# A change to a kernel

A Trainium2 kernel in raw Bass. Each change is traced through the code before it is run; then its result is given, and at the end why.

## The inputs

The reference program's inputs, by name, type and shape:

~~~text
x: float32 [16, 512, 256]
adj: float32 [512, 512]
L0_gnn_Wq: float32 [256, 256]
L0_gnn_Wk: float32 [256, 256]
L0_gnn_Wv: float32 [256, 256]
L1_gnn_weight: float32 [256, 256]
L1_gnn_bias: float32 [256]
L2_gnn_w3_w: float32 [256, 512]
L2_gnn_w3_b: float32 [256]
L2_gnn_u3_w: float32 [256, 256]
L2_gnn_u3_b: float32 [256]
L2_gnn_w4_w: float32 [256, 512]
L2_gnn_w4_b: float32 [256]
L2_gnn_w5_w: float32 [256, 512]
L2_gnn_w5_b: float32 [256]
L2_gnn_u5_w: float32 [256, 256]
L2_gnn_u5_b: float32 [256]
L3_gnn_Wq: float32 [256, 256]
L3_gnn_bq: float32 [256]
L3_gnn_Wk: float32 [256, 256]
L3_gnn_bk: float32 [256]
L3_gnn_Wv: float32 [256, 256]
L3_gnn_bv: float32 [256]
L3_gnn_Wo: float32 [256, 256]
L3_gnn_bo: float32 [256]
~~~

## The kernel

This version passes the check below. Parts that the changes do not touch are left out, as marked.

~~~python
import numpy as np
from contextlib import ExitStack
import concourse.bass as bass
from concourse import mybir
F32 = mybir.dt.float32
F32R = mybir.dt.float32r
ALU = mybir.AluOpType
ACT = mybir.ActivationFunctionType
AX = mybir.AxisListType
P = 128
LANES = 2
STEPS = 3
HEADS = 8
EPS = 1e-5
NEG = 1.0e9
def gnn_stack(nc, x, adj, wq0, wk0, wv0, w1, b1, w3, bw3, u3, bu3, w4, bw4, w5, bw5, u5, bu5,
              wq, bq, wk, bk, wv, bv, wo, bo, out):
    B, N, D = x.shape
    NT = N // P
    DT = D // P
    ITERS = B // LANES
    HD = D // HEADS
    PAIRS = HEADS // 2
    HEADJOBS = LANES * HEADS
    QT = NT * HEADJOBS
    UNIT = 2 * DT * N
    LT = (NT - 1) * HEADJOBS
    RING = 3 * NT
# ... lines 29 to 31 left out
    with ExitStack() as ctx:
        def sb(name, shape, dt=F32):
            return ctx.enter_context(nc.sbuf_tensor(name, shape, dt))
        def sem(name):
            return ctx.enter_context(nc.semaphore(name))
        def sems(name, n=LANES):
            return [sem(f"{name}{k}") for k in range(n)]
# ... lines 39 to 42 left out
        W = {n: sb(f"W_{n}", [P, 2, DT, D], F32R) for n in wnames}
# ... lines 44 to 47 left out
        crow = sb("crow", [P, D])
# ... lines 49 to 56 left out
        xn = sb("xn", [P, LANES, NT, D])
# ... lines 58 to 68 left out
        ra = sb("ra", [P, 11 * UNIT - N], F32R)
        pt_whole = sb("pt_whole", [P, N])
        def fview(word, a, b):
            return fa[:, word:word + a * b].rearrange("p (a b) -> p a b", a=a)
        def rview(unit, a, b, units=1):
            return ra[:, unit * UNIT:(unit + units) * UNIT].rearrange("p (s a b) -> p s a b", a=a, b=b)
        def f32(v):
            return v.bitcast(F32)
        H, L = 0, 1
        XNS = [rview(0, NT, D), rview(1, NT, D)]
        HTS = [rview(2, DT, N), rview(3, DT, N)]
        AB = [rview(4, DT, N), rview(5, DT, N)]
        RELH = [ra[:, (2 + l) * UNIT:(3 + l) * UNIT].rearrange("p (a b) -> p a b", a=NT) for l in range(2)]
        RELL = [ra[:, (4 + l) * UNIT:(5 + l) * UNIT].rearrange("p (a b) -> p a b", a=NT) for l in range(2)]
        STK = rview(0, 2, N, units=2)
        SRC = [rview(2, 4, N, units=2), rview(4, 4, N, units=2)]
        VP = ra[:, 6 * UNIT:8 * UNIT].rearrange("p (a e c) -> p a e c", e=2, c=P)
        X3T = rview(8, DT, N)
        PT = ra[:, 9 * UNIT:].rearrange("p (s b) -> p s b", b=N)
        REL = [fview(0, NT, N), fview(NT * N, NT, N)]
        XS = [fview(0, NT, D), fview(NT * N, NT, D)]
        hT = [fview(0, DT, N), fview(DT * N, DT, N)]
        tr, tz, thv = [fview((2 + k) * DT * N, DT, N) for k in range(3)]
        SC = fview(0, RING, N)
        XIN = [fview(2 * NT * N + l * NT * D, NT, D) for l in range(LANES)]
        assert (HEADJOBS - 2) % 3 == 2
        ps = ctx.enter_context(nc.psum_tensor("ps", [P, 8, N], F32))
        def pair(b):
            return ps[:, b:b + 2, :]
        Y = (6, 4)
        QK = ((2, 3, 4, 5), (4, 5, 6, 7))
        def natural(b):
            return ps[:, b:b + 2, :].rearrange("p b (t d) -> p (b t) d", d=D)
        adj_in = sem("adj_loaded"); w0_in = sem("layer_0_weights_loaded"); w2_in = sem("layer_2_weights_loaded")
        w3_in = sem("other_weights_loaded"); c_dve = sem("dve_chain")
        VIA_PSUM = ["g0", "wv0", "w4", "wd", "w5", "u3", "u5"]
        WT_BANK = [4, 5, 6, 7, 0, 1, 2]
        DIRECT = ["w1", "wk", "wv", "wo", "wq"]
        s_act = sem("setup_act"); s_dve = sem("setup_dve"); s_pe = sem("setup_pe"); s_pool = sem("setup_pool")
        NW, ND = len(VIA_PSUM), len(DIRECT)
# ... lines 109 to 120 left out
        u_ps = sems("u_ps"); u_h = sems("u_h"); u_l = sems("u_l"); o_ps = sems("o_ps")
        ln_v = sems("ln_var"); ln_r = sems("ln_rstd")
        x1s_f = sems("x1_scaled"); x1_r = sems("x1_ready"); x1s_h = sems("x1s_h"); x1s_l = sems("x1s_l"); xb_r = sems("x1_plus_bias")
        t_ps = sems("t_ps"); t_h = sems("t_h"); t_l = sems("t_l"); o1_ps = sems("o1_ps")
        x2_r = sems("x2_ready")
# ... lines 126 to 134 left out
        vv_ps = sems("v_ps"); vv_h = sems("v_h"); vv_l = sems("v_l")
# ... lines 136 to 142 left out
        CHAIN = 48 + 8
        W3_LOADS = 4 + 8 + 7 + 2
        gates = {"dve": sem("dve_gate"), "pool": sem("pool_gate"), "sp": sem("sp_gate")}
        def settle(eng, who):
            eng.sem_inc(gates[who], 1)
# ... lines 148 to 156 left out
        def _(sp):
            def rows(ap):
                return ap.rearrange("(t p) d -> p t d", p=P)
            sp.dma_start(adj_n[:, :, :], rows(adj)).then_inc(adj_in, 16)
            for group, loads in ((w0_in, ((stk0, wk0), (stq0, wq0), (stv0, wv0))),
                                 (w2_in, ((st4, w4), (st3, w3), (st5, w5), (stu3, u3), (stu5, u5))),
                                 (w3_in, ((stq, wq), (st1, w1), (stkk, wk), (stvv, wv)))):
                for dst, src in loads:
                    sp.dma_start(dst, rows(src)).then_inc(group, 16)
            wo_rows = wo.rearrange("(j e p) d -> e p j d", e=2, p=HD)
            bv_rows = bv.rearrange("(j e p) -> e p j", e=2, p=HD)
# ... lines 168 to 180 left out
            with sp.Fori(0, ITERS) as it:
                for n in range(HEADJOBS):
# ... lines 183 to 192 left out
                    if n == HEADS + 5:
                        sp.wait_ge(x4_r[0], it + 1)
                        settle(sp, "sp")
                        sp.dma_start(ov[0][it], xn[:, 0, :, :]).then_inc(out_done[0], 16)
                sp.wait_ge(x4_r[1], it + 1)
                settle(sp, "sp")
                sp.dma_start(ov[1][it], xn[:, 1, :, :]).then_inc(out_done[1], 16)
            for l in range(LANES):
                sp.wait_ge(out_done[l], 16 * (ITERS + 1))
        @block.gpsimd
        def _(gp):
            nc.gpsimd.memset(ident[:, :], 0.0).then_inc(s_pool, 1)
            nc.gpsimd.memset(mhalf[:, 0:4], -0.5).then_inc(s_pool, 1)
            nc.gpsimd.memset(mhalf[:, 4:8], -1.0).then_inc(s_pool, 1)
            nc.gpsimd.memset(ones1[:, :], 1.0).then_inc(s_pool, 1)
            gp.wait_ge(s_pool, consts + 4)
            nc.gpsimd.affine_select(out=ident[:, :], in_=ident[:, :], compare_op=ALU.not_equal, fill=1.0,
                                    base=0, pattern=[[-1, P]], channel_multiplier=1).then_inc(s_pool, 1)
            gp.wait_ge(s_dve, deg + 1)
            nc.gpsimd.tensor_tensor(dtmp[:, 2, :], dtmp[:, 1, :], mhalf[:, 0:NT], ALU.pow).then_inc(s_pool, 1)
            def load_x(l, i, k):
                settle(gp, "pool")
                gp.dma_start(XIN[l], xv[l][i]).then_inc(x_in[l], 16)
            def split_x(l, k):
                gp.wait_ge(x_in[l], 16 * k + 16)
                settle(gp, "pool")
                nc.gpsimd.tensor_scalar(XNS[l][:, H], XIN[l], 1.0, 1.0, ALU.mult, ALU.mult).then_inc(xs_h[l], 1)
                gp.wait_ge(xs_h[l], k + 1)
                nc.gpsimd.tensor_tensor(XNS[l][:, L], XIN[l], f32(XNS[l][:, H]), ALU.subtract).then_inc(xs_l[l], 1)
            gp.wait_ge(s_pe, wt_ps + 2)
            for l in range(LANES):
                load_x(l, 0, 0)
            for l in range(LANES):
                split_x(l, 0)
            gp.wait_ge(w3_in, 16 * W3_LOADS)
            nc.gpsimd.tensor_scalar(stq, stq, float(HD) ** -0.5, 1.0, ALU.mult, ALU.mult).then_inc(s_pool, 1)
            for k, name in enumerate(DIRECT):
                gp.wait_ge(s_act, wd_h + k + 1)
                nc.gpsimd.tensor_tensor((Wo if name == "wo" else W[name])[:, L], direct[name],
                                        f32((Wo if name == "wo" else W[name])[:, H]), ALU.subtract).then_inc(s_pool, 1)
            gp.wait_ge(s_pool, wd_l + ND)
            gp.wait_ge(s_pe, crow_ps + 1)
            nc.gpsimd.tensor_scalar(mask[:, :, :], adj_n[:, :, :], -1.0, NEG, ALU.add, ALU.mult).then_inc(s_pool, 1)
            nc.gpsimd.memset(f32(ra[:, 6 * UNIT:8 * UNIT]), 0.0).then_inc(s_pool, 1)
            gp.wait_ge(s_dve, biases + 1)
            with gp.Fori(0, ITERS) as it:
                def rstd_of(l, k):
                    gp.wait_ge(ln_v[l], it * 4 + (k + 1))
                    nc.gpsimd.tensor_tensor(rstd[:, l, :], veps[:, l, :], mhalf[:, 0:NT],
                                            ALU.pow).then_inc(ln_r[l], 1)
                def squares(l):
                    gp.wait_ge(sq_f[l], it + 1)
                    for t in range(1, NT):
                        nc.gpsimd.tensor_tensor(REL[l][:, 0], REL[l][:, 0], REL[l][:, t],
                                                ALU.add).then_inc(sq_s[l], 1)
                        if t < NT - 1:
                            gp.wait_ge(sq_s[l], it * (NT - 1) + t)
                def rnorm_of(l):
                    gp.wait_ge(ssq_c[l], it + 1)
                    nc.gpsimd.tensor_tensor(rnorm[:, l, :], ssq[:, l, :], mhalf[:, 0:NT],
                                            ALU.pow).then_inc(rn_r[l], 1)
                def add_row(l, row, signal):
                    for t in range(NT):
                        ins = nc.gpsimd.tensor_tensor(xn[:, l, t], xn[:, l, t], row[:, :], ALU.add)
                    ins.then_inc(signal[l], 1)
                squares(0)
                rnorm_of(0)
                squares(1)
                rstd_of(0, 0)
                rnorm_of(1)
                gp.wait_ge(x1_r[0], it + 1)
                add_row(0, b1row, xb_r)
                rstd_of(1, 0)
                gp.wait_ge(x1_r[1], it + 1)
                add_row(1, b1row, xb_r)
                rstd_of(0, 1)
                rstd_of(1, 1)
                rstd_of(0, 2)
                rstd_of(1, 2)
                for l in range(LANES):
                    gp.wait_ge(x3_ps[l], it + 1)
                    add_row(l, crow, xc_r)
                for n in range(HEADJOBS):
                    for c in range(0, NT, 2):
                        gp.wait_ge(ex, it * QT + (n * NT + c + 2))
                        s0 = (n % 3) * NT + c
                        nc.gpsimd.tensor_tensor(rsum[:, s0:s0 + 2], esum[:, s0:s0 + 2], mhalf[:, 4:6],
                                                ALU.pow).then_inc(rs_r, 1)
                        gp.wait_ge(rs_r, it * (QT // 2) + ((n * NT + c) // 2 + 1))
                        settle(gp, "pool")
                        for t in range(2):
                            nc.gpsimd.tensor_scalar(SC[:, s0 + t], SC[:, s0 + t], rsum[:, s0 + t:s0 + t + 1], 1.0,
                                                    ALU.mult, ALU.mult).then_inc(nrm, 1)
                    if n == HEADS + 3:
                        rstd_of(0, 3)
                gp.wait_ge(pt_ps, it * QT + (QT - NT))
                for l in range(LANES):
                    load_x(l, (it + 1) % ITERS, it + 1)
                gp.wait_ge(sc_ps, it * QT + QT)
                for l in range(LANES):
                    split_x(l, it + 1)
                rstd_of(1, 3)
        @block.scalar
        def _(act):
            def copy(dst, src):
                return nc.scalar.copy(dst, src)
            def xT_hi(l, k):
                act.wait_ge(xT_ps[l], k + 1)
                copy(HTS[l][:, H], pair(4 * l)).then_inc(xT_h[l], 1)
            def y_hi(l, k):
                act.wait_ge(y_ps[l], k + 1)
                copy(AB[l][:, H], pair(Y[l])).then_inc(y_h[l], 1)
            for t in range(NT):
                act.wait_ge(s_pe, adjT_ps + t + 1)
# ... lines 307 to 315 left out
            for name in DIRECT:
                if name == "wq":
                    act.wait_ge(s_pool, wq_s + 1)
                copy((Wo if name == "wo" else W[name])[:, H], direct[name]).then_inc(s_act, 1)
            for l in range(LANES):
                y_hi(l, 0)
            act.wait_ge(s_dve, biases + 1)
            act.sem_inc(z_t, 1)
            act.sem_inc(v_t, 1)
            with act.Fori(0, ITERS) as it:
                v = it + 1
                def hi(dst, src, ready, signal, value=None):
                    act.wait_ge(ready, v if value is None else value)
                    copy(dst, src).then_inc(signal, 1)
                def rel_hi(l):
                    for c in range(2):
                        t = slice(2 * c, 2 * c + 2)
                        hi(RELH[l][:, t], REL[l][:, t], rel_f[l], rel_h[l], it * 2 + (c + 1))
                def square(l):
                    act.wait_ge(rel_l[l], v)
                    nc.scalar.activation(REL[l][:, :, :], REL[l][:, :, :], ACT.Square).then_inc(sq_f[l], 1)
                rel_hi(0)
                square(0)
                rel_hi(1)
                hi(AB[0][:, H], pair(0), u_ps[0], u_h[0], it * 2 + 2)
                square(1)
                hi(AB[1][:, H], pair(4), u_ps[1], u_h[1], it * 2 + 2)
                hi(XNS[0][:, H], XS[0], x1s_f[0], x1s_h[0])
                hi(AB[0][:, H], pair(0), t_ps[0], t_h[0])
                hi(XNS[1][:, H], XS[1], x1s_f[1], x1s_h[1])
                hi(AB[1][:, H], pair(4), t_ps[1], t_h[1])
                hi(XNS[0][:, H], xn[:, 0], x2_r[0], xn_h[0])
                hi(HTS[0][:, H], pair(0), hT_ps[0], hT_h[0])
                for j in range(STEPS):
                    for l in range(LANES):
                        m = it * 6 + (j * 2 + l + 1)
                        o = 1 - l
# ... lines 353 to 377 left out
                def qk_hi(l, i):
                    d, k = i // 2, i % 2
                    act.wait_ge(qk_ps[l], it * 4 + (i + 1))
                    nc.scalar.activation(SRC[l][:, d, 2 * k], ps[:, QK[l][i]], ACT.Identity,
                                         bias=cols[:, (BQ, BK)[k], d:d + 1]).then_inc(qk_h[l], 1)
                def v_hi(l, b):
                    act.wait_ge(s_pool, vp_zero + 1)
                    act.wait_ge(vv_ps[l], v)
                    src = natural(b).rearrange("p t (j e c) -> p (t j) e c", e=2, c=HD)
                    copy(VP[:, :, 0, 0:HD], src[:, :, 0])
                    copy(VP[:, :, 1, 2 * HD:3 * HD], src[:, :, 1]).then_inc(vv_h[l], 1)
                for i in range(4):
                    qk_hi(0, i)
                for n in range(-2, HEADJOBS + 1):
                    def prob_hi(q):
                        if 0 <= n < HEADJOBS:
                            if n > 0:
                                act.wait_ge(pv, it * QT + ((n - 1) * NT + q + 1))
                            hi(PT[:, 2 * q + H] if q < NT - 1 else pt_whole[:, :], ps[:, 4 + q], pt_ps, pt_h, it * QT + (n * NT + q + 1))
                    def exponentials(q):
                        if n + 2 < HEADJOBS:
                            g = ((n + 2) * NT + q) % RING
                            act.wait_ge(ttr, it * QT + ((n + 2) * NT + q + 1 + 2))
                            nc.scalar.activation(SC[:, g], SC[:, g], ACT.Exp, bias=nmax[:, g:g + 1], scale=-1.0,
                                                 accum_out=esum[:, g:g + 1]).then_inc(ex, 1)
                    prob_hi(0)
                    prob_hi(1)
                    exponentials(0)
                    if n == -1:
                        hi(X3T[:, H], pair(6), x3_ps[1], x3_h[1])
                    prob_hi(2)
                    exponentials(1)
                    if n == -2:
                        v_hi(0, 2)
                    exponentials(2)
                    exponentials(3)
                    prob_hi(3)
                    if n == -1:
                        for i in range(4):
                            qk_hi(1, i)
                    if n == HEADS:
                        v_hi(1, 0)
                for l in range(LANES):
# ... lines 421 to 424 left out
        def _(dve):
            TT, STT, TS = nc.vector.tensor_tensor, nc.vector.scalar_tensor_tensor, nc.vector.tensor_scalar
            steps = [0]
            def prep(ins):
                steps[0] += 1
                ins.then_inc(c_dve, 1)
            def settled():
                dve.wait_ge(c_dve, steps[0])
            def xT_lo(l, k):
                dve.wait_ge(xT_h[l], k + 1)
                TT(HTS[l][:, L], pair(4 * l), f32(HTS[l][:, H]), ALU.subtract).then_inc(xT_l[l], 1)
            def y_lo(l, k):
                dve.wait_ge(y_h[l], k + 1)
                TT(AB[l][:, L], pair(Y[l]), f32(AB[l][:, H]), ALU.subtract).then_inc(y_l[l], 1)
            dve.wait_ge(adj_in, 16)
            prep(nc.vector.reduce_sum(dtmp[:, 0, :], adj_n[:, :, :], AX.X))
            settled()
            TS(dtmp[:, 1, :], dtmp[:, 0, :], 1.2e-38, None, ALU.max).then_inc(s_dve, 1)
            for t in range(NT):
                dve.wait_ge(s_act, adjT_h + t + 1)
# ... lines 445 to 450 left out
            TT(st3[:, :, 0:D], st3[:, :, 0:D], st4[:, :, 0:D], ALU.subtract).then_inc(s_dve, 1)
            TT(st5[:, :, 0:D], st5[:, :, 0:D], st5[:, :, D:2 * D], ALU.add).then_inc(s_dve, 1)
            TS(stu5, stu5, 0.5, None, ALU.mult).then_inc(s_dve, 1)
            dve.wait_ge(s_pool, deg_r + 1)
            prep(TS(dtmp[:, 0, :], dtmp[:, 0, :], 0.0, None, ALU.is_gt))
# ... lines 456 to 461 left out
            dve.wait_ge(s_act, lo_sum + 1)
            TS(inexact[:, 1:2], inexact[:, 0:1], 0.0, None, ALU.not_equal).then_inc(s_dve, 1)
            for l in range(LANES):
                xT_lo(l, 0)
# ... lines 466 to 475 left out
            settled()
            TS(bvb[:, :, :], bvb[:, :, :], 0.5, None, ALU.mult).then_inc(s_dve, 1)
            prep(TS(cols[:, BZ, :], cols[:, BZ, :], 0.5, None, ALU.mult))
            prep(TS(cols[:, BR, :], cols[:, BR, :], 0.5, None, ALU.mult))
            settled()
            y_lo(0, 0)
            dve.wait_ge(s_pe, crow_ps + 1)
            TT(crow[:, :], crow[:, :], ps[:, 3, 0:D], ALU.add).then_inc(s_dve, 1)
            y_lo(1, 0)
            for _ in range(2):
                dve.sem_inc(ttr, 1)
            with dve.Fori(0, ITERS) as it:
                v = it + 1
                done = [0]
                def link(ins):
                    done[0] += 1
                    ins.then_inc(c_dve, 1)
                    dve.wait_ge(c_dve, it * CHAIN + (steps[0] + done[0]))
                def lo(dst, src, hi, wait_sem, value, signal):
                    dve.wait_ge(wait_sem, value)
                    TT(dst, src, f32(hi), ALU.subtract).then_inc(signal, 1)
                def statistics(l):
                    for t in range(NT):
                        ins = nc.vector.bn_stats(stats[:, l, t, :], xn[:, l, t, :])
                    link(ins)
                    settle(dve, "dve")
                    for t in range(NT):
                        ins = nc.vector.bn_aggr(mv[:, l, t, :], stats[:, l, t, :])
                    link(ins)
                    TS(veps[:, l, :], mv[:, l, :, 1], EPS, None, ALU.add).then_inc(ln_v[l], 1)
                def normalize(l, k, signal):
                    dve.wait_ge(ln_r[l], it * 4 + (k + 1))
                    if k == 0:
                        link(TT(rsd[:, l, :], rstd[:, l, :], dinv[:, :], ALU.mult))
                        for t in range(NT):
                            ins = TS(XS[l][:, t], xn[:, l, t], mv[:, l, t, 0:1], rsd[:, l, t:t + 1],
                                     ALU.subtract, ALU.mult)
                        ins.then_inc(x1s_f[l], 1)
                    for t in range(NT):
                        ins = TS(xn[:, l, t], xn[:, l, t], mv[:, l, t, 0:1], rstd[:, l, t:t + 1],
                                 ALU.subtract, ALU.mult)
                    ins.then_inc(signal[l], 1)
                def residual(l, b, scale, x):
                    for t in range(NT):
                        ins = STT(xn[:, l, t], natural(b)[:, t], scale[:, t:t + 1], x[:, t],
                                  ALU.mult, ALU.add)
                    link(ins)
                def rel_of(l):
                    dve.wait_ge(s_ps[l], v)
                    for c in range(2):
                        t = slice(2 * c, 2 * c + 2)
                        TT(REL[l][:, t], pair(4 * l + 2 * c), adj_n[:, t], ALU.mult).then_inc(rel_f[l], 1)
                    for c in range(2):
                        t = slice(2 * c, 2 * c + 2)
                        dve.wait_ge(rel_h[l], it * 2 + (c + 1))
                        ins = TT(RELL[l][:, t], REL[l][:, t], f32(RELH[l][:, t]), ALU.subtract)
                    ins.then_inc(rel_l[l], 1)
                def after_layer_0(l):
                    dve.wait_ge(ssq_ps[l], v)
                    nc.vector.tensor_copy(ssq[:, l, :], ps[:, 4 * l, 0:NT]).then_inc(ssq_c[l], 1)
                    dve.wait_ge(rn_r[l], v)
                    dve.wait_ge(o_ps[l], v)
                    dve.wait_ge(out_done[l], it * 16 + 16)
                    dve.wait_ge(s_pool, wd_l + ND)
                    residual(l, 4 * l + 2, rnorm[:, l], XIN[l])
                    statistics(l)
                def after_layer_1(l):
                    dve.wait_ge(o1_ps[l], v)
                    dve.wait_ge(xb_r[l], v)
                    residual(l, 4 * l + 2, dinv, xn[:, l])
                    statistics(l)
                    normalize(l, 1, x2_r)
                def enter_layer_2(l, b):
                    dve.wait_ge(hT_h[l], it * 3 + 1)
                    nc.vector.tensor_copy(hT[l], pair(b)).then_inc(h_f[l], 1)
                    TT(HTS[l][:, L], pair(b), f32(HTS[l][:, H]), ALU.subtract).then_inc(hT_l[l], 1)
                rel_of(0)
                rel_of(1)
                lo(AB[0][:, L], pair(0), AB[0][:, H], u_h[0], v, u_l[0])
                after_layer_0(0)
                lo(AB[1][:, L], pair(4), AB[1][:, H], u_h[1], v, u_l[1])
                normalize(0, 0, x1_r)
                lo(XNS[0][:, L], XS[0], XNS[0][:, H], x1s_h[0], v, x1s_l[0])
                after_layer_0(1)
                lo(AB[0][:, L], pair(0), AB[0][:, H], t_h[0], v, t_l[0])
                normalize(1, 0, x1_r)
                lo(XNS[1][:, L], XS[1], XNS[1][:, H], x1s_h[1], v, x1s_l[1])
                after_layer_1(0)
                lo(AB[1][:, L], pair(4), AB[1][:, H], t_h[1], v, t_l[1])
                lo(XNS[0][:, L], xn[:, 0], XNS[0][:, H], xn_h[0], it * 3 + 1, xn_l[0])
                enter_layer_2(0, 0)
                after_layer_1(1)
                def after_layer_2(l, count):
                    dve.wait_ge(tp_ps[l], count)
                    link(TT(xn[:, l], natural(6), xn[:, l], ALU.add))
                    statistics(l)
                def qk_lo(l, i):
                    d, k = i // 2, i % 2
                    dve.wait_ge(qk_h[l], it * 4 + (i + 1))
                    STT(SRC[l][:, d, 2 * k + L], ps[:, QK[l][i]], cols[:, (BQ, BK)[k], d:d + 1],
                        f32(SRC[l][:, d, 2 * k]), ALU.add, ALU.subtract).then_inc(qk_l[l], 1)
                for j in range(STEPS):
                    for l in range(LANES):
                        m = it * 6 + (j * 2 + l + 1)
                        o = 1 - l
                        last = l == 1 and j == STEPS - 1
                        lo(AB[0][:, L], pair(0), AB[0][:, H], a_h, m, a_l)
                        if j + l > 0 and not last:
                            lo(HTS[o][:, L], hT[o], HTS[o][:, H], hT_h[o], it * 3 + (j + 1 + l), hT_l[o])
                            lo(XNS[o][:, L], natural(6), XNS[o][:, H], xn_h[o], it * 3 + (j + 1 + l), xn_l[o])
                        if last:
                            after_layer_2(0, it * 3 + 3)
                        dve.wait_ge(r_t, m)
                        link(STT(tr, tr, 1.0, hT[l], ALU.add, ALU.mult))
                        link(nc.vector.tensor_copy(AB[1][:, H], tr))
                        TT(AB[1][:, L], tr, f32(AB[1][:, H]), ALU.subtract).then_inc(rh_l, 1)
                        if l == 0 and j == 0:
                            lo(XNS[1][:, L], xn[:, 1], XNS[1][:, H], xn_h[1], it * 3 + 1, xn_l[1])
# ... lines 594 to 601 left out
                        if last:
                            qk_lo(0, 0)
                            qk_lo(0, 1)
                        STT(hT[l], tz, 0.5, hT[l], ALU.mult, ALU.add).then_inc(h_f[l], 1)
                def v_lo(l, b):
                    dve.wait_ge(vv_h[l], v)
                    src = natural(b).rearrange("p t (j e c) -> p (t j) e c", e=2, c=HD)
                    TT(VP[:, :, 0, HD:2 * HD], src[:, :, 0], f32(VP[:, :, 0, 0:HD]), ALU.subtract)
                    TT(VP[:, :, 1, 3 * HD:4 * HD], src[:, :, 1], f32(VP[:, :, 1, 2 * HD:3 * HD]),
                       ALU.subtract).then_inc(vv_l[l], 1)
                def after_layer_3(l):
                    dve.wait_ge(yo_ps[l], v)
                    dve.wait_ge(xc_r[l], v)
                    TT(xn[:, l], natural(2), xn[:, l], ALU.add).then_inc(yo_r[l], 1)
                qk_lo(0, 2)
                qk_lo(0, 3)
                dve.wait_ge(s_pool, mask_r + 1)
                for n in range(-2, HEADJOBS + 1):
                    def masked(q):
                        if n + 2 < HEADJOBS:
                            g = ((n + 2) * NT + q) % RING
                            dve.wait_ge(sc_ps, it * QT + ((n + 2) * NT + q + 1))
                            if n >= 1 and q == 0:
                                dve.wait_ge(pt_ps, it * QT + n * NT)
                            settle(dve, "dve")
                            nc.vector.tensor_tensor_reduce(
                                out=SC[:, g], in0=ps[:, ((n + 2) * NT + q) % 2], in1=mask[:, q], scale=-1.0,
                                scalar=3.0e38, op0=ALU.add, op1=ALU.min, accum_out=nmax[:, g:g + 1]
                            ).then_inc(ttr, 1)
                    def prob_lo(q):
                        if 0 <= n < HEADJOBS:
                            lo(PT[:, 2 * q + L], ps[:, 4 + q], PT[:, 2 * q + H], pt_h, it * QT + (n * NT + q + 1), pt_l)
# ... lines 634 to 650 left out
                    if n >= 2 and n % 2 == 0:
# ... lines 652 to 654 left out
                        dve.wait_ge(pv, it * QT + n * NT)
                        link(nc.vector.tensor_copy(dst[:, tile, k + H], src))
                        TT(dst[:, tile, k + L], src, f32(dst[:, tile, k + H]), ALU.subtract).then_inc(ot_l, 1)
                    if n == HEADS:
                        v_lo(1, 0)
                        after_layer_3(0)
                    if n == HEADS + 1:
                        dve.wait_ge(yo_r[0], v)
                        statistics(0)
                    if n == HEADS + 2:
                        normalize(0, 3, x4_r)
                for l in range(LANES):
                    xT_lo(l, it + 1)
                after_layer_3(1)
                dve.wait_ge(yo_r[1], v)
                statistics(1)
# ... lines 671 to 675 left out
        def _(pe):
            mm = nc.tensor.matmul
            def mm3(dst, w_h, w_l, m_h, m_l, first, last, again=False):
                mm(dst, w_h, m_h, start=first, stop=False, skip_group_check=again)
                mm(dst, w_l, m_h, start=False, stop=False, skip_group_check=again)
                return mm(dst, w_h, m_l, start=False, stop=last, skip_group_check=again)
            def through(b, w, src, first=True, last=True, again=False):
                for o in range(DT):
                    c = slice(o * P, (o + 1) * P)
                    for d in range(DT):
                        ins = mm3(ps[:, b + o, :], w[:, H, d, c], w[:, L, d, c], src[:, H, d], src[:, L, d],
                                  first and d == 0, last and d == DT - 1, again)
                return ins
            def gather(b, xs, mh, ml, o):
                c = slice(o * P, (o + 1) * P)
                for t in range(NT):
                    ins = mm3(ps[:, b + o, :], xs[:, H, t, c], xs[:, L, t, c], mh[:, t], ml[:, t],
                              t == 0, t == NT - 1)
                return ins
            def gather_adj(b, xs):
                for o in range(DT):
                    mm(ps[:, b + o, :], xs[:, H, 0, o * P:(o + 1) * P], adjT[:, H, 0], start=True, stop=False)
                with pe.If(lo_words > 0):
                    for o in range(DT):
                        for t in range(NT):
                            mm(ps[:, b + o, :], xs[:, H, t, o * P:(o + 1) * P], adjT[:, L, t],
                               start=False, stop=False)
                for o in range(DT):
                    c = slice(o * P, (o + 1) * P)
                    for t in range(1, NT):
                        mm(ps[:, b + o, :], xs[:, H, t, c], adjT[:, H, t], start=False, stop=False)
                    for t in range(NT):
                        ins = mm(ps[:, b + o, :], xs[:, L, t, c], adjT[:, H, t], start=False, stop=t == NT - 1)
                return ins
            def to_natural(b, src, w):
                dst = natural(b)
                for t in range(NT):
                    c = slice(t * P, (t + 1) * P)
                    for d in range(DT):
                        ins = mm3(dst[:, t], src[:, H, d, c], src[:, L, d, c], w[:, H, d], w[:, L, d],
                                  d == 0, d == DT - 1)
                return ins
            def transpose_nodes(b, src):
                for d in range(DT):
                    for t in range(NT):
                        ins = nc.tensor.transpose(ps[:, b + d, t * P:(t + 1) * P], src[:, t, d * P:(d + 1) * P],
                                                  ident[:, :])
                return ins
            def transpose_features(b, src):
                dst = natural(b)
                for t in range(NT):
                    for d in range(DT):
                        ins = nc.tensor.transpose(dst[:, t, d * P:(d + 1) * P], src[:, d, t * P:(t + 1) * P],
                                                  ident[:, :])
                return ins
# ... lines 731 to 753 left out
            def x_transposed(l, k):
                pe.wait_ge(x_in[l], 16 * k + 16)
                transpose_nodes(4 * l, XIN[l]).then_inc(xT_ps[l], 1)
            def y_of(l, k):
                pe.wait_ge(xT_l[l], k + 1)
                through(Y[l], W["g0"], HTS[l]).then_inc(y_ps[l], 1)
# ... lines 760 to 773 left out
            with pe.Fori(0, ITERS) as it:
                v = it + 1
                def gram(l):
                    pe.wait_ge(y_l[l], v)
                    for t in range(NT):
                        c = slice(t * P, (t + 1) * P)
                        for d in range(DT):
                            ins = mm3(ps[:, 4 * l + t, :], HTS[l][:, H, d, c], HTS[l][:, L, d, c],
                                      AB[l][:, H, d], AB[l][:, L, d], d == 0, d == DT - 1)
                    ins.then_inc(s_ps[l], 1)
                def u_of(l, o):
                    if o == 0:
                        pe.wait_ge(rel_l[l], v)
                        pe.wait_ge(xs_l[l], v)
                    gather(4 * l, XNS[l], RELH[l], RELL[l], o).then_inc(u_ps[l], 1)
                def out_0(l):
                    pe.wait_ge(u_l[l], v)
                    pe.wait_ge(sq_s[l], it * (NT - 1) + (NT - 1))
                    for t in range(NT):
                        ins = mm(ps[:, 4 * l, t:t + 1], REL[l][:, 0, t * P:(t + 1) * P], ones1[:, :],
                                 start=True, stop=True)
                    ins.then_inc(ssq_ps[l], 1)
                    to_natural(4 * l + 2, AB[l], W["wv0"]).then_inc(o_ps[l], 1)
                def t_of(l):
                    pe.wait_ge(x1s_l[l], v)
                    gather_adj(4 * l, XNS[l]).then_inc(t_ps[l], 1)
                def out_1(l):
                    pe.wait_ge(s_pool, wd_l + ND)
                    pe.wait_ge(t_l[l], v)
                    to_natural(4 * l + 2, AB[l], W["w1"]).then_inc(o1_ps[l], 1)
                def h_transposed(l, b):
                    pe.wait_ge(x2_r[l], v)
                    transpose_nodes(b, xn[:, l]).then_inc(hT_ps[l], 1)
                gram(0)
                gram(1)
# ... lines 809 to 811 left out
                out_0(0)
                u_of(1, 1)
                out_0(1)
                t_of(0)
                out_1(0)
                t_of(1)
                h_transposed(0, 0)
                out_1(1)
                def x3_transposed(l, b):
                    pe.wait_ge(x3_r[l], v)
                    transpose_nodes(b, xn[:, l]).then_inc(x3_ps[l], 1)
                for j in range(STEPS):
                    for l in range(LANES):
                        m = it * 6 + (j * 2 + l + 1)
                        o = 1 - l
                        pe.wait_ge(xn_l[l], it * 3 + (j + 1))
                        if l == 0 and j == 0:
                            pe.wait_ge(hT_l[0], it * 3 + 1)
                        gather_adj(0, XNS[l]).then_inc(a_ps, 1)
                        pe.wait_ge(hT_l[l], it * 3 + (j + 1))
                        pe.wait_ge(z_t, m)
# ... lines 833 to 836 left out
                        pe.wait_ge(a_l, m)
                        through(2, W["w4"], AB[0], first=False).then_inc(r_ps, 1)
                        pe.wait_ge(v_t, m)
                        through(4, W["w5"], AB[0], last=False)
                        if l == 0 and j == 0:
                            h_transposed(1, 6)
                        pe.wait_ge(r_t, m)
                        through(2, W["wd"], AB[0], first=False, again=True).then_inc(z_ps, 1)
                        if l == 1 and j == STEPS - 1:
                            x3_transposed(0, 0)
                        pe.wait_ge(rh_l, m)
                        through(4, W["u5"], AB[1], first=False).then_inc(v_ps, 1)
                def qk_of(l, i):
                    w = W[("wq", "wk")[i % 2]]
                    c = slice(i // 2 * P, (i // 2 + 1) * P)
                    for d in range(DT):
                        ins = mm3(ps[:, QK[l][i], :], w[:, H, d, c], w[:, L, d, c], X3T[:, H, d], X3T[:, L, d],
                                  d == 0, d == DT - 1)
                    ins.then_inc(qk_ps[l], 1)
                pe.wait_ge(x3_l[0], v)
                pe.wait_ge(z_t, it * 6 + 7)
                qk_of(0, 0)
                qk_of(0, 1)
                pe.wait_ge(v_t, it * 6 + 7)
                qk_of(0, 2)
                qk_of(0, 3)
                pe.wait_ge(h_f[1], it * 4 + 4)
                transpose_features(6, hT[1]).then_inc(tp_ps[1], 1)
                pe.wait_ge(qk_l[0], it * 4 + 2)
                to_natural(2, X3T, W["wv"]).then_inc(vv_ps[0], 1)
                for n in range(-2, HEADJOBS + 1):
                    if 0 <= n < HEADJOBS:
                        pe.wait_ge(nrm, it * QT + (n + 1) * NT)
                    s = n - 1
                    pr = s // 2
                    if n >= 1:
# ... lines 873 to 881 left out
                    for k in range(NT):
# ... lines 883 to 886 left out
                        if n == 0:
                            pe.wait_ge(qk_l[1], it * 4 + (k + 1))
                        if 0 <= n < HEADJOBS:
                            for q in range(NT):
# ... lines 891 to 894 left out
                        if n >= 1:
                            w = VP[:, k * PAIRS + pr % PAIRS, s % 2, :]
                            dst = ps[:, 2 + pr % 2, :]
                            if k < NT - 1:
                                mm(dst, w, PT[:, 2 * k + H], start=s % 2 == 0 and k == 0, stop=False)
                                mm(dst, w, PT[:, 2 * k + L], start=False, stop=False).then_inc(pv, 1)
                            else:
                                mm(dst, f32(w), pt_whole[:, :], start=False, stop=s % 2 == 1).then_inc(pv, 1)
                        if n + 2 < HEADJOBS:
                            g = (n + 2) * NT + k
                            if k == 0:
                                slot = (n + 2) % 4
                                pe.wait_ge(stk[slot], it * (64 * HEADJOBS // 4) + 64 * ((n + 2) // 4 + 1))
                            pe.wait_ge(ttr, it * QT + (g + 1))
                            mm(ps[:, g % 2, :], STK[:, slot, 0, k * P:(k + 1) * P], STK[:, slot, 1, :],
                               start=True, stop=True).then_inc(sc_ps, 1)
                    if n == -2:
                        x3_transposed(1, 6)
                    if n == -1:
                        pe.wait_ge(x3_l[1], v)
                        for i in range(4):
                            qk_of(1, i)
                    if n == HEADS:
                        pe.wait_ge(ttr, it * QT + ((n + 3) * NT + 2))
                        to_natural(0, X3T, W["wv"]).then_inc(vv_ps[1], 1)
                    if n == HEADJOBS:
                        pe.wait_ge(ttr, it * QT + (QT + 2))
# ... lines 922 to 936 left out
_INS = ["x", "adj", "L0_gnn_Wq", "L0_gnn_Wk", "L0_gnn_Wv", "L1_gnn_weight", "L1_gnn_bias",
# ... lines 938 to 940 left out
def kernel(**inputs):
# ... lines 942 to 945 left out
    for name in _INS:
        a = np.ascontiguousarray(inputs[name])
        arrays[f"in_{name}"] = a
        args.append(nc.dram_tensor(f"in_{name}", a.shape, mybir.dt.from_np(a.dtype), kind="ExternalInput").ap())
    shape = tuple(inputs["x"].shape)
    args.append(nc.dram_tensor("out_0", shape, F32, kind="ExternalOutput").ap())
# ... lines 952 to 955 left out
~~~

## The check

Each version is built for the chip and then run in the instruction-level simulator with its race detector on. The run must end, and the outputs must be finite and agree with the reference within bounds. A version can fail by a data race, a semaphore race, a deadlock, NaN or inf, wrong values, a read of memory that it has not written, or a refusal by the build. The simulator fills memory that was never written with NaN and refuses most reads of bytes that still belong to an earlier tile. The race detector takes semaphore waits and drains, with what follows from them, as order. Queue order serves between TensorE's matmuls and transposes, except in the row-tile case below; on another engine it does not order a compute instruction's write after an earlier compute instruction's read, whatever the distance. It also counts as data races, when nothing orders them, two engines on one PSUM bank and 32-partition quadrant, reads included; two matmuls from different row tiles of one tiling mode into one bank and quadrant; and two Pool instructions in which different Q7 cores both read or both write the same 16 partitions, the cores being counted from each operand's start partition. A wait on an engine's compute instruction covers its earlier compute instructions. Most reads of SBUF or PSUM bytes last written under another tensor's name are refused, padding included.

## Change 1, to the kernel above

~~~diff
--- before.py
+++ after.py
@@ -268,10 +268,9 @@
                 rstd_of(0, 1)
                 rstd_of(1, 1)
                 rstd_of(0, 2)
+                gp.wait_ge(x3_ps[0], it + 1)
+                add_row(0, crow, xc_r)
                 rstd_of(1, 2)
-                for l in range(LANES):
-                    gp.wait_ge(x3_ps[l], it + 1)
-                    add_row(l, crow, xc_r)
                 for n in range(HEADJOBS):
                     for c in range(0, NT, 2):
                         gp.wait_ge(ex, it * QT + (n * NT + c + 2))
@@ -283,8 +282,13 @@
                         for t in range(2):
                             nc.gpsimd.tensor_scalar(SC[:, s0 + t], SC[:, s0 + t], rsum[:, s0 + t:s0 + t + 1], 1.0,
                                                     ALU.mult, ALU.mult).then_inc(nrm, 1)
-                    if n == HEADS + 3:
+                    if n == HEADS + 2:
                         rstd_of(0, 3)
+                    if 3 <= n < 3 + NT:
+                        if n == 3:
+                            gp.wait_ge(x3_ps[1], it + 1)
+                        nc.gpsimd.tensor_tensor(xn[:, 1, n - 3], xn[:, 1, n - 3], crow[:, :],
+                                                ALU.add).then_inc(xc_r[1], 1)
                 gp.wait_ge(pt_ps, it * QT + (QT - NT))
                 for l in range(LANES):
                     load_x(l, (it + 1) % ITERS, it + 1)
@@ -327,6 +331,9 @@
                 def hi(dst, src, ready, signal, value=None):
                     act.wait_ge(ready, v if value is None else value)
                     copy(dst, src).then_inc(signal, 1)
+                def hi_tiles(dst, b, ready, signal):
+                    for o in range(DT):
+                        hi(dst[:, H, o], ps[:, b + o], ready, signal, it * DT + (o + 1))
                 def rel_hi(l):
                     for c in range(2):
                         t = slice(2 * c, 2 * c + 2)
@@ -337,13 +344,13 @@
                 rel_hi(0)
                 square(0)
                 rel_hi(1)
-                hi(AB[0][:, H], pair(0), u_ps[0], u_h[0], it * 2 + 2)
+                hi_tiles(AB[0], 0, u_ps[0], u_h[0])
                 square(1)
-                hi(AB[1][:, H], pair(4), u_ps[1], u_h[1], it * 2 + 2)
+                hi_tiles(AB[1], 4, u_ps[1], u_h[1])
                 hi(XNS[0][:, H], XS[0], x1s_f[0], x1s_h[0])
-                hi(AB[0][:, H], pair(0), t_ps[0], t_h[0])
+                hi_tiles(AB[0], 0, t_ps[0], t_h[0])
                 hi(XNS[1][:, H], XS[1], x1s_f[1], x1s_h[1])
-                hi(AB[1][:, H], pair(4), t_ps[1], t_h[1])
+                hi_tiles(AB[1], 4, t_ps[1], t_h[1])
                 hi(XNS[0][:, H], xn[:, 0], x2_r[0], xn_h[0])
                 hi(HTS[0][:, H], pair(0), hT_ps[0], hT_h[0])
                 for j in range(STEPS):
@@ -403,15 +410,15 @@
                     prob_hi(0)
                     prob_hi(1)
                     exponentials(0)
-                    if n == -1:
-                        hi(X3T[:, H], pair(6), x3_ps[1], x3_h[1])
                     prob_hi(2)
                     exponentials(1)
                     if n == -2:
                         v_hi(0, 2)
+                    if n == -1:
+                        hi(X3T[:, H], pair(6), x3_ps[1], x3_h[1])
+                    prob_hi(3)
                     exponentials(2)
                     exponentials(3)
-                    prob_hi(3)
                     if n == -1:
                         for i in range(4):
                             qk_hi(1, i)
@@ -494,6 +501,8 @@
                 def lo(dst, src, hi, wait_sem, value, signal):
                     dve.wait_ge(wait_sem, value)
                     TT(dst, src, f32(hi), ALU.subtract).then_inc(signal, 1)
+                def lo_tile(dst, b, o, ready, signal):
+                    lo(dst[:, L, o], ps[:, b + o], dst[:, H, o], ready, it * DT + (o + 1), signal)
                 def statistics(l):
                     for t in range(NT):
                         ins = nc.vector.bn_stats(stats[:, l, t, :], xn[:, l, t, :])
@@ -530,9 +539,10 @@
                         dve.wait_ge(rel_h[l], it * 2 + (c + 1))
                         ins = TT(RELL[l][:, t], REL[l][:, t], f32(RELH[l][:, t]), ALU.subtract)
                     ins.then_inc(rel_l[l], 1)
-                def after_layer_0(l):
+                def norms(l):
                     dve.wait_ge(ssq_ps[l], v)
                     nc.vector.tensor_copy(ssq[:, l, :], ps[:, 4 * l, 0:NT]).then_inc(ssq_c[l], 1)
+                def after_layer_0(l):
                     dve.wait_ge(rn_r[l], v)
                     dve.wait_ge(o_ps[l], v)
                     dve.wait_ge(out_done[l], it * 16 + 16)
@@ -544,24 +554,30 @@
                     dve.wait_ge(xb_r[l], v)
                     residual(l, 4 * l + 2, dinv, xn[:, l])
                     statistics(l)
-                    normalize(l, 1, x2_r)
                 def enter_layer_2(l, b):
                     dve.wait_ge(hT_h[l], it * 3 + 1)
                     nc.vector.tensor_copy(hT[l], pair(b)).then_inc(h_f[l], 1)
                     TT(HTS[l][:, L], pair(b), f32(HTS[l][:, H]), ALU.subtract).then_inc(hT_l[l], 1)
                 rel_of(0)
                 rel_of(1)
-                lo(AB[0][:, L], pair(0), AB[0][:, H], u_h[0], v, u_l[0])
+                lo_tile(AB[0], 0, 0, u_h[0], u_l[0])
+                lo_tile(AB[0], 0, 1, u_h[0], u_l[0])
+                lo_tile(AB[1], 4, 0, u_h[1], u_l[1])
+                norms(0)
                 after_layer_0(0)
-                lo(AB[1][:, L], pair(4), AB[1][:, H], u_h[1], v, u_l[1])
+                lo_tile(AB[1], 4, 1, u_h[1], u_l[1])
                 normalize(0, 0, x1_r)
                 lo(XNS[0][:, L], XS[0], XNS[0][:, H], x1s_h[0], v, x1s_l[0])
+                norms(1)
                 after_layer_0(1)
-                lo(AB[0][:, L], pair(0), AB[0][:, H], t_h[0], v, t_l[0])
+                lo_tile(AB[0], 0, 0, t_h[0], t_l[0])
+                lo_tile(AB[0], 0, 1, t_h[0], t_l[0])
                 normalize(1, 0, x1_r)
                 lo(XNS[1][:, L], XS[1], XNS[1][:, H], x1s_h[1], v, x1s_l[1])
                 after_layer_1(0)
-                lo(AB[1][:, L], pair(4), AB[1][:, H], t_h[1], v, t_l[1])
+                lo_tile(AB[1], 4, 0, t_h[1], t_l[1])
+                lo_tile(AB[1], 4, 1, t_h[1], t_l[1])
+                normalize(0, 1, x2_r)
                 lo(XNS[0][:, L], xn[:, 0], XNS[0][:, H], xn_h[0], it * 3 + 1, xn_l[0])
                 enter_layer_2(0, 0)
                 after_layer_1(1)
@@ -580,6 +596,8 @@
                         o = 1 - l
                         last = l == 1 and j == STEPS - 1
                         lo(AB[0][:, L], pair(0), AB[0][:, H], a_h, m, a_l)
+                        if j + l == 0:
+                            normalize(1, 1, x2_r)
                         if j + l > 0 and not last:
                             lo(HTS[o][:, L], hT[o], HTS[o][:, H], hT_h[o], it * 3 + (j + 1 + l), hT_l[o])
                             lo(XNS[o][:, L], natural(6), XNS[o][:, H], xn_h[o], it * 3 + (j + 1 + l), xn_l[o])
@@ -611,7 +629,7 @@
                        ALU.subtract).then_inc(vv_l[l], 1)
                 def after_layer_3(l):
                     dve.wait_ge(yo_ps[l], v)
-                    dve.wait_ge(xc_r[l], v)
+                    dve.wait_ge(xc_r[l], v if l == 0 else it * NT + NT)
                     TT(xn[:, l], natural(2), xn[:, l], ALU.add).then_inc(yo_r[l], 1)
                 qk_lo(0, 2)
                 qk_lo(0, 3)
@@ -658,10 +676,9 @@
                     if n == HEADS:
                         v_lo(1, 0)
                         after_layer_3(0)
-                    if n == HEADS + 1:
                         dve.wait_ge(yo_r[0], v)
                         statistics(0)
-                    if n == HEADS + 2:
+                    if n == HEADS + 1:
                         normalize(0, 3, x4_r)
                 for l in range(LANES):
                     xT_lo(l, it + 1)
@@ -692,7 +709,7 @@
                     ins = mm3(ps[:, b + o, :], xs[:, H, t, c], xs[:, L, t, c], mh[:, t], ml[:, t],
                               t == 0, t == NT - 1)
                 return ins
-            def gather_adj(b, xs):
+            def gather_adj(b, xs, tile_done=None):
                 for o in range(DT):
                     mm(ps[:, b + o, :], xs[:, H, 0, o * P:(o + 1) * P], adjT[:, H, 0], start=True, stop=False)
                 with pe.If(lo_words > 0):
@@ -706,6 +723,8 @@
                         mm(ps[:, b + o, :], xs[:, H, t, c], adjT[:, H, t], start=False, stop=False)
                     for t in range(NT):
                         ins = mm(ps[:, b + o, :], xs[:, L, t, c], adjT[:, H, t], start=False, stop=t == NT - 1)
+                    if tile_done:
+                        ins.then_inc(tile_done, 1)
                 return ins
             def to_natural(b, src, w):
                 dst = natural(b)
@@ -787,7 +806,7 @@
                         pe.wait_ge(xs_l[l], v)
                     gather(4 * l, XNS[l], RELH[l], RELL[l], o).then_inc(u_ps[l], 1)
                 def out_0(l):
-                    pe.wait_ge(u_l[l], v)
+                    pe.wait_ge(u_l[l], it * DT + DT)
                     pe.wait_ge(sq_s[l], it * (NT - 1) + (NT - 1))
                     for t in range(NT):
                         ins = mm(ps[:, 4 * l, t:t + 1], REL[l][:, 0, t * P:(t + 1) * P], ones1[:, :],
@@ -796,10 +815,10 @@
                     to_natural(4 * l + 2, AB[l], W["wv0"]).then_inc(o_ps[l], 1)
                 def t_of(l):
                     pe.wait_ge(x1s_l[l], v)
-                    gather_adj(4 * l, XNS[l]).then_inc(t_ps[l], 1)
+                    gather_adj(4 * l, XNS[l], t_ps[l])
                 def out_1(l):
                     pe.wait_ge(s_pool, wd_l + ND)
-                    pe.wait_ge(t_l[l], v)
+                    pe.wait_ge(t_l[l], it * DT + DT)
                     to_natural(4 * l + 2, AB[l], W["w1"]).then_inc(o1_ps[l], 1)
                 def h_transposed(l, b):
                     pe.wait_ge(x2_r[l], v)
@@ -815,8 +834,8 @@
                 t_of(0)
                 out_1(0)
                 t_of(1)
+                out_1(1)
                 h_transposed(0, 0)
-                out_1(1)
                 def x3_transposed(l, b):
                     pe.wait_ge(x3_r[l], v)
                     transpose_nodes(b, xn[:, l]).then_inc(x3_ps[l], 1)
@@ -860,10 +879,10 @@
                 pe.wait_ge(v_t, it * 6 + 7)
                 qk_of(0, 2)
                 qk_of(0, 3)
+                pe.wait_ge(qk_l[0], it * 4 + 2)
+                to_natural(2, X3T, W["wv"]).then_inc(vv_ps[0], 1)
                 pe.wait_ge(h_f[1], it * 4 + 4)
                 transpose_features(6, hT[1]).then_inc(tp_ps[1], 1)
-                pe.wait_ge(qk_l[0], it * 4 + 2)
-                to_natural(2, X3T, W["wv"]).then_inc(vv_ps[0], 1)
                 for n in range(-2, HEADJOBS + 1):
                     if 0 <= n < HEADJOBS:
                         pe.wait_ge(nrm, it * QT + (n + 1) * NT)
@@ -900,6 +919,8 @@
                                 mm(dst, w, PT[:, 2 * k + L], start=False, stop=False).then_inc(pv, 1)
                             else:
                                 mm(dst, f32(w), pt_whole[:, :], start=False, stop=s % 2 == 1).then_inc(pv, 1)
+                        if n == -1 and k == 2:
+                            x3_transposed(1, 6)
                         if n + 2 < HEADJOBS:
                             g = (n + 2) * NT + k
                             if k == 0:
@@ -908,8 +929,6 @@
                             pe.wait_ge(ttr, it * QT + (g + 1))
                             mm(ps[:, g % 2, :], STK[:, slot, 0, k * P:(k + 1) * P], STK[:, slot, 1, :],
                                start=True, stop=True).then_inc(sc_ps, 1)
-                    if n == -2:
-                        x3_transposed(1, 6)
                     if n == -1:
                         pe.wait_ge(x3_l[1], v)
                         for i in range(4):
~~~

### Trace

1. Hunks in diff order.
   - Pool: `add_row(0, crow, xc_r)` goes before `rstd_of(1, 2)`. Lane 1's row add becomes four single-tile adds at n=3..6, with four `xc_r[1]` increments. `rstd_of(0, 3)` moves from n=11 to n=10.
   - ACT: `hi_tiles` splits the `AB` high copies (u and t phases) into one copy per tile, banks 0/1 and 4/5, on `u_ps`, `u_h`, `t_ps`, `t_h`. The X3T copy (banks 6/7) moves after `exponentials(1)`, and `prob_hi(3)` moves before `exponentials(2)`.
   - DVE: `lo_tile` splits the low parts the same way, on `u_l`, `t_l`. `norms` is split out of `after_layer_0`. `normalize(l, 1, x2_r)` moves later. The `xc_r[1]` wait becomes `it * NT + NT`. `statistics(0)` goes to n=8 and `normalize(0, 3, x4_r)` to n=9.
   - PE: `gather_adj` gains `tile_done`. `u_l` and `t_l` waits become `it * DT + DT`. `out_1(1)` goes before `h_transposed(0, 0)`, lane 0's value product before `transpose_features(6, hT[1])`, and `x3_transposed(1, 6)` to n=-1, k=2.

2. Pool row add. At n=3 there is `gp.wait_ge(x3_ps[1], it + 1)`. PE raises it at n=-1, k=2, before PE n=0. Pool n=3 needs `ex` for head 3, which comes later still, so there is no new cycle. Writes to `xn[:, 1, 0..3]` follow the transposes that read `xn[:, 1]`. Counts: four increments per trip, wait 4 at it=0 and 8 at it=1, matching. For lane 0, `add_row` increments once, and `v` stays right.

3. Does `gp.wait_ge(x3_ps[0], ...)` ahead of `rstd_of(1, 2)` make a cycle? `x3_transposed(0, 0)` stands in PE's last GRU step, before `transpose_features(6, hT[1])`, which feeds lane 1's statistics. It does not need lane 1's rstd. `rstd_of(0, 2)` still precedes it. It closes.

4. `rstd_of(0, 3)` at Pool n=10 needs `statistics(0)`, at DVE n=8. `normalize(0, 3)` at the end of DVE n=9 needs Pool's heads up to 10. Their exponentials are issued in ACT n=8 from scores masked in DVE n=8. Both sides shift by one, and the order holds.

5. Semaphore counts of the tile split. `u_of(l, o)` increments `u_ps[l]` once per tile: 1 and 2 at it=0, 3 and 4 at it=1. `hi_tiles` waits `it * DT + (o + 1)` = 1, 2, then 3, 4 (the two-bank pairs show DT=2). `u_h` and `u_l` each rise by 2, and `out_0` waits 2, then 4. `gather_adj` increments after o=0's last matmul and after o=1's, so `t_ps` counts likewise. The counts agree.

6. PSUM under the split. With `u_ps[0]` at 1, ACT reads bank 0 while PE writes bank 1 in `u_of(0, 1)`. The PSUM page of the Trainium skill places collisions per bank and quadrant, so different banks are safe. In `t_of`, after the first increment only bank 1 is still written. `out_0` writes bank 0 only after both low tiles, which follow both high copies. PSUM is sound here.

7. SBUF under the split: what else lies in the bytes that `hi_tiles` writes? `AB = [rview(4, DT, N), rview(5, DT, N)]`, so `AB[0]` is unit 4 of `ra`, viewed as [2, DT, N]. `RELL = [ra[:, (4 + l) * UNIT:(5 + l) * UNIT]...` with a=NT, so `RELL[0]` is also unit 4. `UNIT = 2 * DT * N`, and NT = 4 (`rel_of` covers tiles in two slices of 2 and banks 4l..4l+3). With DT=2, UNIT is 4N words. `AB[0][:, H, 0]` is words 0..N-1 of unit 4, and `RELL[0][:, 0]` is those same words.

8. Who still reads `RELL[0]` then? `u_of(l, o)` calls `gather(4 * l, XNS[l], RELH[l], RELL[l], o)`. For each t, `gather` issues `mm3(..., mh[:, t], ml[:, t], ...)`, whose last matmul has `m_l` as moving operand. Both output tiles o=0 and o=1 therefore read all of `RELL[0]`, tile 0 included; o selects only columns of `XNS`.

9. Trip it=0. The first `u_of(0, ·)` completes and `u_ps[0]` becomes 1. ACT's new first copy in `hi_tiles(AB[0], 0, u_ps[0], u_h[0])` waits only for `it * DT + 1` = 1, then writes `AB[0][:, H, 0]`, the bytes of `RELL[0][:, 0]`. The other `u_of(0, ·)` still has its `ml[:, 0]` matmul to run, and its own increment brings the count to 2. The removed line waited `it * 2 + 2`, so it let ACT write only after both gathers.

10. Does anything else order that ACT write after the second gather? ACT's earlier waits on this path are `rel_f[0]`, `rel_l[0]` and `rel_f[1]`, all raised by DVE upstream of the gathers. DVE's lane-0 low tile follows ACT. PE's `u_of(0, 1)` waits `rel_l[0]` and `xs_l[0]`, with no wait on `u_h`. Lines 809 to 811, just after the grams, are left out. Whichever order they give the two lane-0 gathers, the first increment precedes the second gather's end. No edge exists, so this is a write-after-read race on SBUF. An unlucky schedule also gives `u` wrong low words in tile 0.

11. Lane 1 repeats it: `AB[1]` is unit 5 and so is `RELL[1]`. ACT's first copy of `hi_tiles(AB[1], 4, ...)` needs `u_ps[1]` = 1, while `u_of(1, 1)`, issued after `out_0(0)`, still reads `RELL[1]`. The DVE write `lo_tile(AB[1], 4, 0, ...)` has the same defect: `AB[1][:, L, 0]` is `RELL[1][:, 2]`, written before `norms(0)`. Since `out_0(0)` is a long job ahead of `u_of(1, 1)`, that overwrite is likely to come first in time.

12. The t phase. `gather_adj` reads `XNS` and `adjT`, not units 4 and 5, so per-tile writes to `AB` there meet no pending read. The earlier `out_0(l)` reads of `AB` precede `t_ps` on PE. That part closes.

13. Late moves. `prob_hi(3)` needs PE's k=3 transposes and products, which follow score k=2, whose `ttr` wait needs masked tile 0 of that n; none needs `exponentials(2)`. The X3T copy now follows `exponentials(1)`, which needs DVE's masked tile 1 at n=-1. DVE's own X3T low part is in left-out lines, so whether it precedes that tile cannot be settled here. The early value product waits `qk_l[0]` 2, produced before the `h_f[1]` that PE formerly awaited, so no cycle arises there.

14. Weighing. The overlap of `AB` with `RELL` is met in the first trip, at the layer 0 gather, before the attention moves whose lines are partly hidden. It is unordered on every schedule. The forecast is a data race reported between ACT's `AB[0][:, H, 0]` write and the PE read of `RELL[0][:, 0]`.

Verdict before the run: it fails with a data race (chance of passing: 3 in 100).

### Result

The version failed with a data race.

~~~text
RaceCondition: Single-core race (core 0)
WRITE(ra) without proper synchronization with prior op READ(ra) which is PE instruction #152, but this WRITE is only synchronized with PE instructions through #149.
Prior Instruction I-2673 :  PE Matmult out=[dt.float32@ps_set+512:[[4096, 128], [1, 512]]] in=[dt.float32r@ra_set+8192:[[22016, 128], [1, 512]], dt.float32r@ra_set+128:[[22016, 128], [1, 128]]] start_tensor_calc=False stop_tensor_calc=False tile_size=(128, 128) tile_position=(0, 0) 
Current Instruction I-770 : ACT TensorCopy wait:S[u_ps0]>=R[Activation_tmp_753] out=[dt.float32r@ra_set+8192:[[22016, 128], [1, 512]]] in=[dt.float32@ps_set:[[4096, 128], [1, 512]]]  update:S[u_h0]++1
~~~

## Trying a fix

Steps 7 to 11 found this fault. The waiting write is ACT's I-770, `ra_set+8192` (unit 4, `UNIT` 2048), on `u_ps0`; the prior read is PE's I-2673, #152, while ACT is ordered only through #149. This repair makes both lanes' first u copies await both gathers, which orders DVE's low writes too.

~~~diff
--- before.py
+++ after.py
@@ -332,7 +332,7 @@
                     act.wait_ge(ready, v if value is None else value)
                     copy(dst, src).then_inc(signal, 1)
-                def hi_tiles(dst, b, ready, signal):
+                def hi_tiles(dst, b, ready, signal, need=1):
                     for o in range(DT):
-                        hi(dst[:, H, o], ps[:, b + o], ready, signal, it * DT + (o + 1))
+                        hi(dst[:, H, o], ps[:, b + o], ready, signal, it * DT + max(need, o + 1))
                 def rel_hi(l):
                     for c in range(2):
@@ -345,7 +345,7 @@
                 square(0)
                 rel_hi(1)
-                hi_tiles(AB[0], 0, u_ps[0], u_h[0])
+                hi_tiles(AB[0], 0, u_ps[0], u_h[0], DT)
                 square(1)
-                hi_tiles(AB[1], 4, u_ps[1], u_h[1])
+                hi_tiles(AB[1], 4, u_ps[1], u_h[1], DT)
                 hi(XNS[0][:, H], XS[0], x1s_f[0], x1s_h[0])
                 hi_tiles(AB[0], 0, t_ps[0], t_h[0])
~~~

With `need` at `DT`, both u copies wait for 2, then 4, so every gather has read `RELL` before ACT or DVE writes there. The t phase keeps its tile waits. Lane 1's wait adds no cycle: `out_0(0)` and `u_of(1, 1)` need neither `norms(0)` nor lane 1's low tile. Increment counts stay. The remaining risk is a second fault in the later moves of `normalize`, the X3T copy or `prob_hi(3)`, whose neighbours are partly left out; passing is likelier. Chance of passing: 82 in 100.

The patched version passed the check.

The run confirms that with both first u copies waiting for `DT` increments the race is gone and no further fault shows in the check; the patched version was not run on a chip. It cures the fault. It gives up the overlap of each lane's first u copy with its second gather; the tile-wise counts, the low tiles and the t phase's split stay. Neither the lane 1 edit nor any moved hunk was tested alone.

## Why change 1 failed

The deciding rule comes from the code and the message: a wait covers only what precedes the increment it meets, and both output tiles of `gather` read `RELL`, so one tile's increment does not free it. In the passing kernel `it * 2 + 2` protected the same bytes.

On a chip the result can be wrong. The Trainium skill's architecture page calls unsynchronised access by two engines a real hazard, and the copy can replace low words before PE reads them (not run).

The trace in hindsight. One clause of step 10 is false: in `u_of` the waits on `rel_l[l]` and `xs_l[l]` stand under `if o == 0:`, so `u_of(0, 1)` has no wait of its own; that it has none on `u_h` stays true, and so does the conclusion. Steps 7 to 10 decided it. The message confirms the named pair; it does not print the trip.

Step 11's lane 1 race follows from the printed lines but was not the reported pair (not run alone); the patched version orders that lane too. Steps 10 and 13 named left-out lines openly; step 3 also rests on left-out code, the source of `x3_r`. The patched version keeps the hunks of steps 2 to 4, 12 and 13 and the counts of step 5 apart from the u copies' first wait, and it passes, which settles their doubts for the check, including the X3T copy's order.

To carry over. When a wait for a whole result is split into per-tile waits, check what else occupies the destination bytes: if the producer's later tiles still read an overlaid operand, the first tile's increment does not free it.
